# A change to a kernel

A Trainium2 kernel in raw Bass. Each change is traced through the code before it is run; then its result is given, and at the end why.

## The inputs

From the reference program:

~~~python
kernel_name = 'mk_conv_seq_d2_conv_nchw64_dc40f8'
~~~

The reference program's inputs, by name, type and shape:

~~~text
x: float32 [4, 64, 80, 80]
L0_conv_mask: float32 [1, 1, 80, 80]
L1_conv_mask: float32 [1, 1, 80, 80]
~~~

## The kernel

This version passes the check below. Parts that the changes do not touch are left out, as marked.

~~~python
from contextlib import ExitStack
import concourse.bass as bass
from concourse import mybir
F32 = mybir.dt.float32
F16 = mybir.dt.float16
ALU = mybir.AluOpType
ACT = mybir.ActivationFunctionType
AX = mybir.AxisListType
LAYERS, IMAGES, C, SIDE = 2, 4, 64, 80
UNITS = LAYERS * IMAGES
HALF = SIDE // 2
STRIPS, TILES = 3, 14
PITCH = HALF + 2
TW = STRIPS * PITCH
FROWS = TILES + 2
FLEN = FROWS * TW + 4
WRAP = 2 * PITCH
CLEN = TILES * TW + WRAP
GLEN = TW + CLEN
CHUNKS = [(0, 4), (4, 4), (8, 3), (11, 3)]
NK = len(CHUNKS)
ZSCALE = 4096.0
BIG = 1.0e30
FREE = 2
ZFREE = 4
SFREE = 4
EXP_AND_LN = 6
def contextual_attention(nc, x, mask0, mask1, ident, valid, out):
    mid = nc.dram_tensor("mid", (IMAGES, C, SIDE, SIDE), F32, kind="Internal").ap()
    with ExitStack() as ctx:
        def sb(name, shape, dt):
            return ctx.enter_context(nc.sbuf_tensor(name, shape, dt))
        def ps(name, shape):
            return ctx.enter_context(nc.psum_tensor(name, shape, F32))
        def sem(name):
            return ctx.enter_context(nc.semaphore(name))
        G = sb("G", [TW, TILES * GLEN], F32)
        HL = sb("HL", [128, FLEN], F16)
        LH = sb("LH", [128, FLEN], F16)
        H1 = sb("H1", [128, FLEN], F16)
        HV = sb("HV", [128, FLEN], F16)
        XP = sb("XP", [128, TILES * STRIPS, 2 * PITCH], F32)
        Bh = sb("Bh", [TW, TILES * 2 * 128], F16)
        Bl = sb("Bl", [TW, TILES * 2 * 128], F16)
        SQ = sb("SQ", [128, FLEN], F32)
        RB = sb("RB", [TW, TILES * TW], F32)
        BC = sb("BC", [TW, CLEN], F32)
        SH = sb("SH", [TW, SFREE, 4 * TW], F32)
        SHJ = sb("SHJ", [TW, 4 * TW], F32)
        Z = sb("Z", [TW, FREE, 4 * TW], F32)
        Zh = sb("Zh", [TW, ZFREE, 4 * TW], F16)
        Zl = sb("Zl", [TW, ZFREE, 4 * TW], F16)
        BX = sb("BX", [128, FROWS * TW], F32)
        S = BX[0:TW, 0:FREE * 4 * TW].rearrange("p (r n) -> p r n", r=FREE)
        OSB = BX[:, FREE * 4 * TW:].rearrange("p (s w) -> p s w", w=2 * PITCH)
        idn = sb("idn", [128, 128], F32)
        ones = sb("ones", [128, 1], F32)
# ... lines 58 to 62 left out
        nsq = sb("nsq", [TW, TILES], F32)
# ... lines 64 to 68 left out
        R = sb("R", [TW, TILES], F32)
        RA = sb("RA", [TW, UNITS * TILES], F32)
# ... lines 71 to 81 left out
        psM = ps("psM", [128, FREE, 512])
        const_in = sem("const_in")
        cleared = sem("cleared")
        mask_in = sem("mask_in")
        mask_step = sem("mask_step")
        mask_cols = sem("mask_cols")
        mask_ready = sem("mask_ready")
        x_in = sem("x_in")
        h_inner = sem("h_inner")
        h_made = sem("h_made")
        l_inner = sem("l_inner")
        l_made = sem("l_made")
        f_in = sem("f_in")
        box_step = sem("box_step")
        norm_cols = sem("norm_cols")
        r_step = sem("r_step")
        root_made = sem("root_made")
        r_psum = sem("r_psum")
        r_rows = sem("r_rows")
        blk_psum = sem("blk_psum")
# ... lines 102 to 106 left out
        act_gate = sem("act_gate")
        dve_gate = sem("dve_gate")
        pe_gate = sem("pe_gate")
        sp_gate = sem("sp_gate")
        pool_gate = sem("pool_gate")
        neg_made = sem("neg_made")
        s_read = sem("s_read")
# ... lines 114 to 127 left out
        z_used = sem("z_used")
        o_read = sem("o_read")
        stored = sem("stored")
        NB = NK * TILES
        GROUPS = 4
        PAIRS = TILES // 2
        CLEARED = 10
        BOX_STEPS = 5
        R_STEPS = 7
        LSE_STEPS = 6
        def cols(k, wrap=True):
            s0, n = CHUNKS[k]
            return (s0 + 1) * TW, n * TW + (WRAP if wrap and k == NK - 1 else 0)
        def out_parts(k):
            s0, n = CHUNKS[k]
            for j in range(STRIPS):
                q = [TILES * j + s for s in range(s0, s0 + n + (k == NK - 1)) if s > 0 or j == 0]
                for a in range(2):
                    rows = [r for r in q if 1 - a <= r <= HALF - a]
                    if rows:
                        yield a, j, rows[0] - TILES * j - s0, len(rows), rows[0] - 1 + a
        def pair_of(k, i):
            return (i + PAIRS - 2) % PAIRS if k == NK - 1 else i
        def block_groups(i):
            return [g for g in (2 * i, 2 * i + 1) if g < PAIRS]
        N_OUT = [len(list(out_parts(k))) for k in range(NK)]
        N_X = 6
        N_F = 6
        block = ctx.enter_context(nc.Block())
        @block.sync
        def _(sp):
            sp.dma_start(idn[:, :], ident).then_inc(const_in, 16)
            sp.dma_start(vld[:, :], valid).then_inc(const_in, 16)
            for layer, m in enumerate((mask0, mask1)):
                sp.dma_start(G[layer:layer + 1, 0:SIDE * SIDE],
                             m.rearrange("o c h w -> (o c) (h w)")).then_inc(mask_in, 16)
            def load_image(src):
                for a in range(2):
                    rows = src.rearrange("c (h two) w -> two c h w", two=2)[1 - a]
                    v = XP[64 * a:64 * a + 64, :, :].rearrange("p (t j) w -> p j t w", j=STRIPS)
                    for j in range(STRIPS):
                        lo, hi = max(TILES * j, 1 - a), min(TILES * (j + 1), HALF + 1 - a)
                        h = lo - 1 + a
                        sp.dma_start(v[:, j, lo - TILES * j:hi - TILES * j, 1:1 + SIDE],
                                     rows[:, h:h + hi - lo, :]).then_inc(x_in, 16)
            def lay_out_features(u):
                sp.wait_ge(h_made, 2 * (u + 1))
                sp.wait_ge(l_made, 2 * (u + 1))
                up, n = slice(64, 128), FLEN
                for dst, src in ((HL[0:64, :], LH[up, :]), (LH[0:64, :], HL[up, :]),
                                 (H1[0:64, :], LH[up, :]), (H1[up, 0:n - 1], LH[up, 1:n]),
                                 (HV[0:64, :], LH[up, :]), (HV[up, 0:n - TW], LH[up, TW:n])):
                    sp.dma_start(dst, src).then_inc(f_in, 16)
            def store_chunk(u, k, dst):
                sp.wait_ge(o_read, (u * NK + k + 1) * 2 + 2 * FREE)
                v = OSB[:, :, :].rearrange("p (s j) w -> p j s w", j=STRIPS)
                for a, j, s, n, h in out_parts(k):
                    rows = dst.rearrange("c (h two) w -> two c h w", two=2)[1 - a]
                    sp.dma_start(rows[:, h:h + n, :],
                                 v[64 * a:64 * a + 64, j, s:s + n, 1:1 + SIDE]).then_inc(stored, 16)
            def shift(u, k, t, slot):
                c0, n = cols(k)
                i = (u * NK + k) * TILES + t
                sp.wait_ge(y_made, i + 1)
                sp.wait_ge(y1_made, i + 1)
                sp.dma_start(SH[1:TW, slot, 1:n], G[0:TW - 1, bass.ds(t * GLEN + c0, n - 1)]).then_inc(sh_in[slot], 16)
            def shift_strip(u, k):
                c0, n = cols(k)
                c = u * NK + k
                sp.wait_ge(y1_made, (c + 1) * TILES + SFREE)
                sp.sem_inc(sp_gate, 1)
                sp.wait_ge(z_made, c * TILES + 1)
                above = (TILES - 1) * GLEN + c0 - TW
                sp.dma_start(SHJ[PITCH:TW, 0:n], G[0:TW - PITCH, above:above + n]).then_inc(shj_in, 16)
            def free_image(u):
                sp.wait_ge(h_inner, u + 1)
                sp.wait_ge(l_inner, u + 1)
                sp.wait_ge(box_step, u * BOX_STEPS + 1)
                sp.sem_inc(sp_gate, 1)
                sp.wait_ge(blk_psum, (u + 1) * PAIRS)
            def unit(u, dst, more, image):
                for k in range(NK):
                    with sp.Fori(0, PAIRS // 2) as i:
                        for t in range(4):
                            shift(u, k, 4 * i + t, (2 * k + t) % SFREE)
                    for t in (TILES - 2, TILES - 1):
                        shift(u, k, t, (2 * k + t) % SFREE)
                    if k == 0 and more:
                        lay_out_features(u + 1)
                    if k >= 1:
                        store_chunk(u, k - 1, dst)
                    shift_strip(u, k)
                store_chunk(u, NK - 1, dst)
                if image is not None:
                    free_image(u + 1)
                    sp.wait_ge(stored, (u + 1) * sum(N_OUT) * 16 + 16)
                    load_image(image)
            def one(tensor, b):
                return tensor[bass.ds(b, 1)].rearrange("o c h w -> (o c) h w")
            sp.sem_inc(stored, 16)
            sp.wait_ge(cleared, CLEARED)
            load_image(x[0])
            lay_out_features(0)
# ... lines 231 to 240 left out
            unit(UNITS - 1, out[IMAGES - 1], False, None)
            sp.wait_ge(stored, (UNITS * sum(N_OUT) + 1) * 16)
        @block.tensor
        def _(pe):
            pe.sem_inc(z_used, ZFREE)
            pe.wait_ge(const_in, 32)
            pe.wait_ge(cleared, CLEARED)
            pe.wait_ge(mask_step, 6)
            for t in range(TILES):
                last = pe.matmul(psM[0:TW, 0, 2 * t:2 * t + 2], SQ[0:LAYERS, t * TW:(t + 1) * TW],
                                 idn[0:LAYERS, 0:LAYERS], start=True, stop=True)
            last.then_inc(mask_cols, 1)
            pe.wait_ge(mask_ready, 1)
            def norms(u):
                pe.wait_ge(box_step, (u + 1) * BOX_STEPS)
                pe.wait_ge(lse_rows, u * GROUPS + 1)
                for t in range(TILES):
                    for dy in range(3):
                        last = pe.matmul(psM[0:TW, 0, t:t + 1], BX[64:128, (t + dy) * TW:(t + dy + 1) * TW],
                                         ones[64:128, :], start=(dy == 0), stop=(dy == 2))
                last.then_inc(norm_cols, 1)
            def spread(u, col, made, read, start=0):
                for g in range(GROUPS):
                    if g >= 2:
                        pe.wait_ge(read, u * GROUPS + g - 1 + start)
                    for t in range(4 * g, min(4 * g + 4, TILES)):
                        last = pe.matmul(psM[0:TW, g % 2, (t % 4) * TW:(t % 4 + 1) * TW],
                                         col[:, t:t + 1].to_broadcast([TW, TW]), idn[0:TW, 0:TW],
                                         start=True, stop=True)
                    last.then_inc(made, 1)
            def block_group(u, g):
                if g == 0:
                    pe.wait_ge(r_rows, (u + 1) * GROUPS)
                if g >= 2:
                    pe.wait_ge(blk_l, u * PAIRS + g - 1)
                for t in (2 * g, 2 * g + 1):
                    for b in range(2):
                        xt = XP[:, t * STRIPS:(t + 1) * STRIPS, :].rearrange("p r w -> p (r w)")[:, b:2 * TW:2]
                        o = (t % 2 * 2 + b) * 128
                        last = pe.transpose(psM[0:TW, g % 2, o:o + 128], xt, idn[:, :])
                last.then_inc(blk_psum, 1)
            TERMS = [(HL, LH, dy, dx) for dy in range(3) for dx in range(3)]
            TERMS += [(H1, H1, dy, 0) for dy in range(3)]
            TERMS += [(HV, HV, 0, 2), (HL, HL, 2, 2)]
            def score_tile(u, k, t, par, at):
                s0, w = CHUNKS[k]
                stored = 0
                if isinstance(t, int):
                    first = s0 if s0 % 2 == 0 else s0 - 1
                    stored = w if t < s0 else max(0, t // 2 * 2 - s0) if t < s0 + w else 0
                    if stored and (t == first + 2 or (k == NK - 1 and at == 0)):
                        pe.wait_ge(g_read, (u * NK + k) * TILES + at + FREE)
                pe.wait_ge(g_read, (u * NK + k) * TILES + at + 1)
                for i in range(stored):
# ... lines 295 to 297 left out
                for i, (st, mv, dy, dx) in enumerate(TERMS if n else ()):
                    lo = (s0 + stored + dy) * TW + dx
                    last = pe.matmul(psG[0:TW, par, stored * TW:w * TW], st[:, bass.ds((t + dy) * TW + dx, TW)],
                                     mv[:, lo:lo + n], start=(i == 0), stop=(i == len(TERMS) - 1))
                last.then_inc(g_ready, 1)
            def paste_tile(u, k, t, par, order, first=False, end=False):
                n = cols(k)[1]
                z = (u * NK + k) * TILES + order
                pe.wait_ge(zl_made, z + 1 + FREE)
                for b in range(2):
                    for i, (w, m) in enumerate(((Bh, Zh), (Bl, Zh), (Bh, Zl))):
                        last = pe.matmul(psO[:, k % 2, b, 0:n],
                                         w[:, bass.ds((2 * t + b) * 128, 128)], m[:, par, 0:n],
                                         start=first and i == 0, stop=end and i == 2)
                last.then_inc(z_used, 1)
            def step(u, z, v, b, more=True):
                if z is not None:
                    pe.wait_ge(o_read, (u * NK + z + 1) * 2)
                def pair(i, odd):
                    first, end = isinstance(i, int) and i == 0, isinstance(i, int) and i == PAIRS - 1
                    if b is not None:
                        for par in range(FREE):
                            score_tile(v, b, 2 * pair_of(b, i) + par, par, 2 * i + par)
                    if z is not None:
                        slot = 2 * ((z + odd) % 2)
                        paste_tile(u, z, 2 * i + 1, slot, 2 * i, first=first)
                        paste_tile(u, z, 0 if end else 2 * i + 2, slot + 1, 2 * i + 1, end=end)
                    if z is None and b == NK - 1:
                        for g in block_groups(i):
                            block_group(v, g)
                lone = 2 if b is None else min(PAIRS - 1, (sum(CHUNKS[b]) + 3) // 4 * 2)
                for i in range(lone):
                    pair(i, i % 2)
                if lone < PAIRS - 1:
                    with pe.Fori(lone // 2, PAIRS // 2) as i:
                        pair(2 * i, 0)
                        pair(2 * i + 1, 1)
                if z == 0 and more:
                    scales(v)
                pair(PAIRS - 1, 0)
            def scales(v):
                pe.wait_ge(r_step, (v + 1) * R_STEPS)
                spread(v, R, r_psum, r_rows)
            def log_sums(v):
                pe.wait_ge(lse_dve, (v + 1) * LSE_STEPS)
                pe.wait_ge(blk_l, (v + 1) * PAIRS)
                spread(v, lse, lse_psum, lse_rows, 1)
            def unit(u, more):
                if more:
                    norms(u + 1)
                for k in range(NK + 1 if more else NK):
                    if k == 1 and more:
                        pe.wait_ge(f_in, (u + 2) * N_F * 16)
                    step(u, k if k < NK else None, u + 1, k - 1 if k >= 1 and more else None, more)
                if more:
                    log_sums(u + 1)
            norms(0)
            scales(0)
            pe.wait_ge(f_in, N_F * 16)
            for k in range(NK):
                step(0, None, 0, k)
# ... lines 359 to 363 left out
        def _(act):
# ... lines 365 to 371 left out
            def high_features(u):
                act.wait_ge(x_in, (u + 1) * N_X * 16)
                if not (isinstance(u, int) and u == 0):
                    act.wait_ge(f_in, u * N_F * 16)
                    act.wait_ge(g_ready, u * NB)
                act.activation(LH[64:128, TW:TW * (TILES + 1)].rearrange("p (r w) -> p r w", w=PITCH)[:, :, 1:1 + HALF],
                               XP[64:128, :, 1:1 + SIDE:2], ACT.Copy).then_inc(h_inner, 1)
                act.wait_ge(h_inner, u + 1)
                act.activation(LH[64:128, PITCH:TW], LH[64:128, TILES * TW:TILES * TW + 2 * PITCH],
                               ACT.Copy).then_inc(h_made, 1)
                act.activation(LH[64:128, (TILES + 1) * TW:(TILES + 1) * TW + 2 * PITCH], LH[64:128, TW + PITCH:2 * TW],
                               ACT.Copy).then_inc(h_made, 1)
            def read_rows(u, g, rows, made, read):
                act.wait_ge(made, u * GROUPS + g + 1)
                n = min(4, TILES - 4 * g) * TW
                act.activation(rows[:, 4 * g * TW:4 * g * TW + n], psM[0:TW, g % 2, 0:n], ACT.Copy).then_inc(read, 1)
            def high_blocks(u, g):
                if g == 0:
                    act.wait_ge(z_used, u * NB + ZFREE)
                act.wait_ge(blk_psum, u * PAIRS + g + 1)
                act.activation(Bh[:, g * 512:(g + 1) * 512], psM[0:TW, g % 2, :], ACT.Copy).then_inc(blk_h, 1)
            def score_pair(u, k, j):
                c0, n = cols(k, False)
                c = (u * NK + k) * TILES
                for par in range(FREE if k < NK - 1 else 0):
                    t = 2 * j + par
                    act.wait_ge(max_made, c + t + 1)
                    if par == 0 and not (isinstance(u, int) and u == 0):
                        act.wait_ge(z_made, c + t + 1 - NB + TILES + 2)
                    act.activation(G[:, bass.ds(t * GLEN + c0, n)], psG[0:TW, par, 0:n], ACT.Copy).then_inc(g_read, 1)
                act.wait_ge(neg_made, (u * NK + k) * PAIRS + j + 1)
                for par in range(FREE):
# ... lines 404 to 408 left out
                    for m, e in enumerate(parts):
                        last = act.activation(e, e, ACT.Exp, bias=nm[:, bass.ds(k * TILES + t, 1)],
                                              accum_out=sg[:, bass.ds((k + m) * TILES + t, 1)])
                    last.then_inc(s_read, 1)
            def softmax_tile(u, k, t):
                c0, n = cols(k)
                i = (u * NK + k) * TILES + t
                act.wait_ge(arg_made, i + 2)
                act.sem_inc(act_gate, 1)
                y = G[:, bass.ds(t * GLEN + c0, n)]
                act.activation(y, y, ACT.Exp, bias=nb[:, bass.ds(u * TILES + t, 1)]).then_inc(y_made, 1)
            def high_pair(u, k, i, odd):
                n = cols(k)[1]
                z = (u * NK + k) * TILES + 2 * i
                slot = 2 * ((k + odd) % 2)
                act.wait_ge(z_used, z + 2)
                for j in range(2):
                    act.wait_ge(z_made, z + j + 2)
                    act.activation(Zh[:, slot + j, 0:n], Z[:, j, 0:n], ACT.Copy, scale=ZSCALE).then_inc(zh_made, 1)
            def read_out(u, k):
                c = u * NK + k
                n = cols(k)[1]
                act.wait_ge(z_used, (c + 1) * TILES + ZFREE)
                act.wait_ge(stored, (u * sum(N_OUT) + sum(N_OUT[:k]) + 1) * 16)
                for b in range(2):
                    act.activation(OSB[:, 0:n // PITCH, b:b + 2 * HALF + 1:2],
                                   psO[:, k % 2, b, 0:n].rearrange("p (s w) -> p s w", w=PITCH)[:, :, 0:HALF + 1],
                                   ACT.Copy, scale=0.25 / ZSCALE).then_inc(o_read, 1)
            def step(u, z, v, b, more=True):
                if z is None:
                    if b < NK - 1:
                        with act.Fori(0, PAIRS) as i:
                            score_pair(v, b, i)
                        return
                    for i in range(PAIRS):
                        score_pair(v, b, i)
                        for g in block_groups(i):
                            high_blocks(v, g)
                    return
                def pair(i, odd):
                    end = isinstance(i, int) and i == PAIRS - 1
                    if not end:
                        high_pair(u, z, i + 1, odd + 1)
                    elif z + 1 < NK:
                        high_pair(u, z + 1, 0, 0)
                    if z + 1 < NK:
                        softmax_tile(u, z + 1, 2 * i)
                        softmax_tile(u, z + 1, 2 * i + 1)
                    if b is not None:
                        score_pair(v, b, i)
                with act.Fori(0, PAIRS // 2 - 1) as i:
                    pair(2 * i, 0)
                    pair(2 * i + 1, 1)
                if z == 0 and more:
                    scales(v)
                pair(PAIRS - 3, 0)
                pair(PAIRS - 2, 1)
                if z == 0 and more:
                    for g in range(GROUPS):
                        read_rows(v, g, RB, r_psum, r_rows)
                pair(PAIRS - 1, 0)
                read_out(u, z)
            def scales(v):
                act.wait_ge(r_step, v * R_STEPS + 1)
                act.activation(lnn[:, :], nsq[:, :], ACT.Ln).then_inc(root_made, 1)
                act.wait_ge(root_made, 2 * v + 1)
                act.activation(root[:, :], lnn[:, :], ACT.Exp, scale=0.5).then_inc(root_made, 1)
            def log_sums(v):
                act.wait_ge(lse_dve, v * LSE_STEPS + 2)
                act.activation(ed[:, :], df[:, :], ACT.Exp).then_inc(lse_act, 1)
                act.wait_ge(lse_dve, v * LSE_STEPS + 4)
                act.activation(lns[:, :], tot[:, :], ACT.Ln).then_inc(lse_act, 1)
            def unit(u, more):
                for t in range(TILES):
                    if t % 2 == 0 and t // 2 < GROUPS:
                        read_rows(u, t // 2, BC, lse_psum, lse_rows)
                    if t == 2 * GROUPS:
                        act.wait_ge(lse_rows, (u + 1) * GROUPS + 1)
                        act.activation(BC[:, TILES * TW:CLEN], BC[:, PITCH:TW], ACT.Copy).then_inc(lse_wrap, 1)
                    if t == TILES - 4 and more:
                        high_features(u + 1)
                    softmax_tile(u, 0, t)
                high_pair(u, 0, 0, 0)
                for k in range(NK + 1 if more else NK):
                    step(u, k if k < NK else None, u + 1, k - 1 if k >= 1 and more else None, more)
                if more:
                    log_sums(u + 1)
            act.wait_ge(cleared, CLEARED)
            high_features(0)
            scales(0)
            for g in range(GROUPS):
                read_rows(0, g, RB, r_psum, r_rows)
            for k in range(NK):
                step(0, None, 0, k)
            log_sums(0)
            with act.Fori(0, UNITS - 1) as u:
                unit(u, True)
            unit(UNITS - 1, False)
        def box_sums(eng, p0, p1, step, base):
            wide, tall = (TILES + 2) * TW, TILES * TW
            sq, bx = SQ[p0:p1, :], BX[p0:p1, :]
            eng.tensor_tensor(bx[:, 0:wide], sq[:, 0:wide], sq[:, 1:wide + 1], ALU.add).then_inc(step, 1)
            eng.wait_ge(step, base + 1)
            eng.tensor_tensor(bx[:, 0:wide], bx[:, 0:wide], sq[:, 2:wide + 2], ALU.add).then_inc(step, 1)
            eng.wait_ge(step, base + 2)
            eng.tensor_tensor(sq[:, 0:tall], bx[:, 0:tall], bx[:, TW:TW + tall], ALU.add).then_inc(step, 1)
            eng.wait_ge(step, base + 3)
            eng.tensor_tensor(sq[:, 0:tall], sq[:, 0:tall], bx[:, 2 * TW:2 * TW + tall], ALU.add).then_inc(step, 1)
        @block.vector
        def _(dve):
            for tile, value in ((XP[:, :, :], 0.0), (HL[:, :].bitcast(F32), 0.0), (LH[:, :].bitcast(F32), 0.0),
                                (H1[:, :].bitcast(F32), 0.0), (HV[:, :].bitcast(F32), 0.0), (ones[:, :], 1.0),
                                (SH[:, :, :], 0.0), (SHJ[:, :], 0.0)):
                dve.memset(tile, value).then_inc(cleared, 1)
            dve.sem_inc(zl_made, FREE)
            dve.sem_inc(arg_made, 1)
            dve.sem_inc(z_made, 1)
            dve.memset(SQ[0:LAYERS, :], 0.0).then_inc(mask_step, 1)
            dve.wait_ge(mask_in, 32)
            dve.wait_ge(mask_step, 1)
            m = G[0:LAYERS, 0:SIDE * SIDE].rearrange("p (h w) -> p h w", w=SIDE)
            f = SQ[0:LAYERS, 0:FROWS * TW].rearrange("p (r j w) -> p j r w", j=STRIPS, w=PITCH)
            for j in range(STRIPS):
                lo, hi = max(TILES * j - 1, 0), min(TILES * j + TILES + 1, HALF)
                r = lo - (TILES * j - 1)
                last = dve.tensor_copy(f[:, j, r:r + hi - lo, 1:1 + HALF], m[:, 2 * lo:2 * hi:2, 0:SIDE:2])
            last.then_inc(mask_step, 1)
            dve.wait_ge(mask_step, 2)
            box_sums(dve, 0, LAYERS, mask_step, 2)
            dve.memset(G[:, :].rearrange("p (t c) -> p t c", c=GLEN)[:, :, 0:TW], 0.0)
            dve.wait_ge(mask_cols, 1)
            dve.wait_ge(const_in, 32)
            dve.tensor_scalar(mmc[:, :, :], psM[0:TW, 0, 0:LAYERS * TILES].rearrange("p (t l) -> p l t", l=LAYERS),
                              0.0, None, ALU.is_equal).then_inc(mask_ready, 1)
            dve.wait_ge(mask_ready, 1)
            for layer in range(LAYERS):
                last = dve.tensor_tensor(mmc[:, layer, :], mmc[:, layer, :], vld[:, :], ALU.mult)
            last.then_inc(mask_ready, 1)
            dve.wait_ge(mask_ready, 2)
            for u in range(UNITS):
                at = slice(u * TILES, (u + 1) * TILES)
                dve.tensor_scalar(mm20[:, at], mmc[:, u // IMAGES, :], 20.0, None, ALU.mult).then_inc(mask_ready, 1)
                dve.tensor_scalar(nb[:, at], mmc[:, u // IMAGES, :], -1.0, BIG, ALU.add, ALU.mult).then_inc(mask_ready, 1)
            dve.tensor_scalar(big[:, :], vld[:, :], -2.0 * BIG, BIG, ALU.mult, ALU.add).then_inc(mask_ready, 1)
            dve.wait_ge(mask_ready, 2 + 2 * UNITS + 1)
            def low_features(u):
                dve.wait_ge(h_inner, u + 1)
                inner = lambda a: a[64:128, TW:TW * (TILES + 1)].rearrange("p (r w) -> p r w", w=PITCH)[:, :, 1:1 + HALF]
                dve.tensor_tensor(inner(HL), XP[64:128, :, 1:1 + SIDE:2], inner(LH), ALU.subtract).then_inc(l_inner, 1)
                dve.wait_ge(l_inner, u + 1)
                dve.tensor_copy(HL[64:128, PITCH:TW], HL[64:128, TILES * TW:TILES * TW + 2 * PITCH]).then_inc(l_made, 1)
                dve.tensor_copy(HL[64:128, (TILES + 1) * TW:(TILES + 1) * TW + 2 * PITCH],
                                HL[64:128, TW + PITCH:2 * TW]).then_inc(l_made, 1)
            def squared_norms(u):
                dve.wait_ge(norm_cols, u + 1)
                dve.tensor_scalar(nsq[:, :], psM[0:TW, 0, 0:TILES], 1e-8, None, ALU.max).then_inc(r_step, 1)
            def scales(u):
                at = u * R_STEPS
                dve.wait_ge(root_made, 2 * (u + 1))
                dve.reciprocal(rcp[:, :], root[:, :]).then_inc(r_step, 1)
                dve.wait_ge(r_step, at + 2)
                dve.tensor_tensor(quo[:, :], nsq[:, :], rcp[:, :], ALU.mult).then_inc(r_step, 1)
                dve.wait_ge(r_step, at + 3)
                dve.tensor_tensor(nrm2[:, :], quo[:, :], root[:, :], ALU.add).then_inc(r_step, 1)
                dve.wait_ge(r_step, at + 4)
                dve.reciprocal(rcp[:, :], nrm2[:, :]).then_inc(r_step, 1)
                dve.wait_ge(r_step, at + 5)
                mm = mm20[:, bass.ds(u * TILES, TILES)]
                dve.tensor_tensor(R[:, :], rcp[:, :], mm, ALU.mult).then_inc(r_step, 1)
                dve.tensor_tensor(RA[:, bass.ds(u * TILES, TILES)], rcp[:, :], mm, ALU.mult).then_inc(r_step, 1)
            def low_blocks(u, g):
                dve.wait_ge(blk_h, u * PAIRS + g + 1)
                at = slice(g * 512, (g + 1) * 512)
                dve.tensor_tensor(Bl[:, at], psM[0:TW, g % 2, :], Bh[:, at], ALU.subtract).then_inc(blk_l, 1)
            def score_pair(u, k, j):
                s0, w = CHUNKS[k]
                n = w * TW
                c = (u * NK + k) * TILES
                for par in range(FREE):
                    dve.wait_ge(g_ready, c + 2 * j + par + 1)
                    dve.wait_ge(s_read, c + 2 * j + par + 1)
                    dve.sem_inc(dve_gate, 1)
                    dve.tensor_tensor_reduce(S[:, par, 0:n], psG[0:TW, par, 0:n], RB[:, s0 * TW:s0 * TW + n], 1.0, 0.0,
                                             ALU.mult, ALU.max, mx[:, par:par + 1]).then_inc(max_made, 1)
                dve.wait_ge(max_made, c + 2 * j + 2)
                dve.tensor_scalar(nm[:, bass.ds(k * TILES + 2 * pair_of(k, j), 2)], mx[:, :], -1.0, None, ALU.mult).then_inc(neg_made, 1)
                if k == NK - 1:
                    for par in range(FREE):
                        at = (2 * pair_of(k, j) + par) * GLEN + cols(k)[0]
                        dve.tensor_copy(G[:, bass.ds(at, n)], psG[0:TW, par, 0:n]).then_inc(g_read, 1)
            def log_sums(u):
                at = u * LSE_STEPS
                by_tile = lambda a: a.rearrange("p (k t) -> p t k", t=TILES)
                dve.wait_ge(s_read, (u + 1) * NB + FREE)
                last = slice((NK - 1) * TILES, NK * TILES)
                dve.tensor_reduce(nM[:, :], by_tile(nm[:, :]), AX.X, ALU.min).then_inc(lse_dve, 1)
                dve.tensor_tensor(sg[:, last], sg[:, last], sg[:, NK * TILES:], ALU.add)
                dve.wait_ge(lse_dve, at + 1)
                dve.tensor_tensor(df[:, :].rearrange("p (k t) -> p k t", t=TILES),
                                  nM[:, :].unsqueeze(1).to_broadcast([TW, NK, TILES]),
                                  nm[:, :].rearrange("p (k t) -> p k t", t=TILES), ALU.subtract).then_inc(lse_dve, 1)
                dve.wait_ge(lse_act, u * 2 + 1)
                dve.tensor_tensor(df[:, :], ed[:, :], sg[:, 0:NK * TILES], ALU.mult).then_inc(lse_dve, 1)
                dve.wait_ge(lse_dve, at + 3)
                dve.tensor_reduce(tot[:, :], by_tile(df[:, :]), AX.X, ALU.add).then_inc(lse_dve, 1)
                dve.wait_ge(lse_act, u * 2 + 2)
                dve.tensor_tensor(tot[:, :], lns[:, :], nM[:, :], ALU.subtract).then_inc(lse_dve, 1)
                dve.wait_ge(lse_dve, at + 5)
                dve.tensor_tensor(lse[:, :], tot[:, :], big[:, :], ALU.max).then_inc(lse_dve, 1)
            def argument(u, k, t):
                c0, n = cols(k)
                g = G[:, bass.ds(t * GLEN + c0, n)]
                dve.scalar_tensor_tensor(out=g, in0=g, scalar=RA[:, bass.ds(u * TILES + t, 1)], in1=BC[:, c0 - TW:c0 - TW + n],
                                         op0=ALU.mult, op1=ALU.subtract).then_inc(arg_made, 1)
            def sum_pair(u, k, i):
                c0, n = cols(k)
                c = u * NK + k
                end = isinstance(i, int) and i == PAIRS - 1
                dve.wait_ge(y1_made, c * TILES + (TILES if end else 2 * i + 3) + SFREE)
                dve.wait_ge(zh_made, c * TILES + 2 * i + FREE)
                dve.wait_ge(zl_made, c * TILES + 2 * i + FREE)
                for j in range(2):
                    t = 0 if end and j == 1 else 2 * i + 1 + j
                    if end and j == 1:
                        dve.wait_ge(shj_in, (c + 1) * 16)
                        above = SHJ[:, 0:n]
                    else:
                        above = G[:, bass.ds((t - 1) * GLEN + c0 - TW, n)]
                    dve.tensor_tensor(Z[:, j, 0:n], G[:, bass.ds(t * GLEN + c0, n)], above, ALU.add).then_inc(z_made, 1)
            def low_pair(u, k, i, odd):
                n = cols(k)[1]
                slot = 2 * ((k + odd) % 2)
                for j in range(2):
                    dve.wait_ge(zh_made, (u * NK + k) * TILES + 2 * i + j + 1 + FREE)
                    dve.scalar_tensor_tensor(out=Zl[:, slot + j, 0:n], in0=Z[:, j, 0:n], scalar=ZSCALE,
                                             in1=Zh[:, slot + j, 0:n], op0=ALU.mult, op1=ALU.subtract).then_inc(zl_made, 1)
            def step(u, z, v, b, more=True):
                if z is None:
                    if b < NK - 1:
                        with dve.Fori(0, PAIRS) as i:
                            score_pair(v, b, i)
                        return
                    for i in range(PAIRS):
                        score_pair(v, b, i)
                        for g in block_groups(i):
                            low_blocks(v, g)
                    return
                def pair(i, odd):
                    end = isinstance(i, int) and i == PAIRS - 1
                    low_pair(u, z, i, odd)
                    if isinstance(i, int):
                        if not end:
                            sum_pair(u, z, i + 1)
                        elif z + 1 < NK:
                            sum_pair(u, z + 1, 0)
                    else:
                        sum_pair(u, z, i + 1)
                    if z + 1 < NK:
                        argument(u, z + 1, 2 * i)
                        argument(u, z + 1, 2 * i + 1)
                    if b is not None:
                        score_pair(v, b, i)
                with dve.Fori(0, PAIRS // 2 - 1) as i:
                    pair(2 * i, 0)
                    pair(2 * i + 1, 1)
                if z == 0 and more:
                    squared_norms(v)
                pair(PAIRS - 3, 0)
                if z == 0 and more:
                    scales(v)
                pair(PAIRS - 2, 1)
                pair(PAIRS - 1, 0)
            def unit(u, more):
                dve.wait_ge(lse_rows, u * GROUPS + 2)
                dve.wait_ge(wrap_made, u + 1)
                dve.sem_inc(dve_gate, 1)
                for t in range(TILES):
                    argument(u, 0, t)
                sum_pair(u, 0, 0)
                if more:
                    low_features(u + 1)
                dve.wait_ge(lse_wrap, u + 1)
                dve.sem_inc(dve_gate, 1)
                for k in range(NK + 1 if more else NK):
                    if k == 1 and more:
                        dve.wait_ge(r_rows, (u + 2) * GROUPS)
                        dve.sem_inc(dve_gate, 1)
                    step(u, k if k < NK else None, u + 1, k - 1 if k >= 1 and more else None, more)
                if more:
                    log_sums(u + 1)
# ... lines 699 to 708 left out
            unit(UNITS - 1, False)
        @block.gpsimd
        def _(pool):
            for tile in (SQ[64:128, :], BX[64:128, :]):
                pool.memset(tile, 0.0).then_inc(cleared, 1)
            pool.sem_inc(y1_made, SFREE)
            def squares(u):
                at = u * BOX_STEPS
                if not (isinstance(u, int) and u == 0):
                    pool.wait_ge(norm_cols, u)
                pool.wait_ge(x_in, (u + 1) * N_X * 16)
                pool.sem_inc(pool_gate, 1)
                f = XP[64:128, :, 1:1 + SIDE:2]
                pool.tensor_tensor(SQ[64:128, TW:TW * (TILES + 1)].rearrange("p (r w) -> p r w", w=PITCH)[:, :, 1:1 + HALF],
                                   f, f, ALU.mult).then_inc(box_step, 1)
                pool.wait_ge(box_step, at + 1)
                pool.sem_inc(pool_gate, 1)
                pool.tensor_copy(SQ[64:128, PITCH:TW], SQ[64:128, TILES * TW:TILES * TW + 2 * PITCH]).then_inc(box_step, 1)
                pool.tensor_copy(SQ[64:128, (TILES + 1) * TW:(TILES + 1) * TW + 2 * PITCH],
                                 SQ[64:128, TW + PITCH:2 * TW]).then_inc(box_step, 1)
                wide = FROWS * TW
                sq, bx = SQ[64:128, :], BX[64:128, :]
                pool.wait_ge(box_step, at + 3)
                if not (isinstance(u, int) and u == 0):
                    pool.wait_ge(s_read, u * NB + FREE)
                    pool.sem_inc(pool_gate, 1)
                pool.tensor_tensor(bx[:, 0:wide], sq[:, 0:wide], sq[:, 1:wide + 1], ALU.add).then_inc(box_step, 1)
                pool.wait_ge(box_step, at + 4)
                pool.tensor_tensor(bx[:, 0:wide], bx[:, 0:wide], sq[:, 2:wide + 2], ALU.add).then_inc(box_step, 1)
            def wrap(u):
                pool.wait_ge(g_read, u * NB + TILES + FREE)
                pool.sem_inc(pool_gate, 1)
                g = G[:, :].rearrange("p (t c) -> p t c", c=GLEN)
                pool.tensor_copy(g[:, :, GLEN - WRAP:GLEN], g[:, :, TW + PITCH:2 * TW]).then_inc(wrap_made, 1)
            def sum_y1(u, k, t, j, i):
                c0, n = cols(k)
                slot = (2 * k + j) % SFREE
                pool.wait_ge(sh_in[slot], (u * (NB // SFREE) + (k * TILES + j) // SFREE + i + 1) * 16)
                g = G[:, bass.ds(t * GLEN + c0, n)]
                pool.tensor_tensor(g, g, SH[:, slot, 0:n], ALU.add).then_inc(y1_made, 1)
            def unit(u, more, image):
                for k in range(NK):
                    with pool.Fori(0, PAIRS // 2) as i:
                        for j in range(4):
                            sum_y1(u, k, 4 * i + j, j, i)
                    for j in range(2):
                        sum_y1(u, k, TILES - 2 + j, j, PAIRS // 2)
                if more:
                    pool.wait_ge(y1_made, (u + 1) * NB + SFREE)
                    pool.wait_ge(z_made, (u + 1) * NB + 1)
                    wrap(u + 1)
                if image:
                    pool.wait_ge(wrap_made, u + 2)
                    squares(u + 2)
                    pool.wait_ge(box_step, (u + 3) * BOX_STEPS)
                    pool.sem_inc(pool_gate, 1)
            pool.wait_ge(cleared, CLEARED)
            squares(0)
            pool.wait_ge(box_step, BOX_STEPS)
            pool.sem_inc(pool_gate, 1)
            wrap(0)
            pool.wait_ge(wrap_made, 1)
            squares(1)
            pool.wait_ge(box_step, 2 * BOX_STEPS)
            pool.sem_inc(pool_gate, 1)
            with pool.Fori(0, UNITS - 2) as u:
                unit(u, True, True)
            unit(UNITS - 2, True, False)
            unit(UNITS - 1, False, False)
def kernel(x, L0_conv_mask, L1_conv_mask):
# ... lines 779 to 791 left out
    ins = [nc.dram_tensor(n, a.shape, mybir.dt.from_np(a.dtype), kind="ExternalInput").ap() for n, a in arrays.items()]
    out = nc.dram_tensor("out", (IMAGES, C, SIDE, SIDE), F32, kind="ExternalOutput").ap()
# ... lines 794 to 796 left out
~~~

## The check

Each version is built for the chip and then run in the instruction-level simulator with its race detector on. The run must end, and the outputs must be finite and agree with the reference within bounds. A version can fail by a data race, a semaphore race, a deadlock, NaN or inf, wrong values, a read of memory that it has not written, or a refusal by the build. The simulator fills memory that was never written with NaN and refuses most reads of bytes that still belong to an earlier tile.

## Change 1, to the kernel above

~~~diff
--- before.py
+++ after.py
@@ -14,6 +14,7 @@
 TW = STRIPS * PITCH
 FROWS = TILES + 2
 FLEN = FROWS * TW + 4
+HT = TILES // 2
 WRAP = 2 * PITCH
 CLEN = TILES * TW + WRAP
 GLEN = TW + CLEN
@@ -92,6 +93,7 @@
         l_inner = sem("l_inner")
         l_made = sem("l_made")
         f_in = sem("f_in")
+        sq_made = sem("sq_made")
         box_step = sem("box_step")
         norm_cols = sem("norm_cols")
         r_step = sem("r_step")
@@ -131,8 +133,9 @@
         NB = NK * TILES
         GROUPS = 4
         PAIRS = TILES // 2
-        CLEARED = 10
-        BOX_STEPS = 5
+        CLEARED = 11
+        SQ_STEPS = 4
+        BOX_STEPS = 2
         R_STEPS = 7
         LSE_STEPS = 6
         def cols(k, wrap=True):
@@ -202,7 +205,8 @@
             def free_image(u):
                 sp.wait_ge(h_inner, u + 1)
                 sp.wait_ge(l_inner, u + 1)
-                sp.wait_ge(box_step, u * BOX_STEPS + 1)
+                sp.sem_inc(sp_gate, 1)
+                sp.wait_ge(sq_made, (u + 1) * SQ_STEPS)
                 sp.sem_inc(sp_gate, 1)
                 sp.wait_ge(blk_psum, (u + 1) * PAIRS)
             def unit(u, dst, more, image):
@@ -250,14 +254,15 @@
                 last = pe.matmul(psM[0:TW, 0, 2 * t:2 * t + 2], SQ[0:LAYERS, t * TW:(t + 1) * TW],
                                  idn[0:LAYERS, 0:LAYERS], start=True, stop=True)
             last.then_inc(mask_cols, 1)
-            pe.wait_ge(mask_ready, 1)
+            pe.wait_ge(mask_ready, 2)
             def norms(u):
                 pe.wait_ge(box_step, (u + 1) * BOX_STEPS)
                 pe.wait_ge(lse_rows, u * GROUPS + 1)
                 for t in range(TILES):
+                    p0, row = (0, t) if t < HT else (64, t - HT)
                     for dy in range(3):
-                        last = pe.matmul(psM[0:TW, 0, t:t + 1], BX[64:128, (t + dy) * TW:(t + dy + 1) * TW],
-                                         ones[64:128, :], start=(dy == 0), stop=(dy == 2))
+                        last = pe.matmul(psM[0:TW, t // HT, row:row + 1], BX[p0:p0 + 64, (row + dy) * TW:(row + dy + 1) * TW],
+                                         ones[p0:p0 + 64, :], start=(dy == 0), stop=(dy == 2))
                 last.then_inc(norm_cols, 1)
             def spread(u, col, made, read, start=0):
                 for g in range(GROUPS):
@@ -326,8 +331,12 @@
                         for g in block_groups(i):
                             block_group(v, g)
                 lone = 2 if b is None else min(PAIRS - 1, (sum(CHUNKS[b]) + 3) // 4 * 2)
+                if z == 0 and more:
+                    lone = 4
                 for i in range(lone):
                     pair(i, i % 2)
+                if z == 0 and more:
+                    norms(v)
                 if lone < PAIRS - 1:
                     with pe.Fori(lone // 2, PAIRS // 2) as i:
                         pair(2 * i, 0)
@@ -343,8 +352,6 @@
                 pe.wait_ge(blk_l, (v + 1) * PAIRS)
                 spread(v, lse, lse_psum, lse_rows, 1)
             def unit(u, more):
-                if more:
-                    norms(u + 1)
                 for k in range(NK + 1 if more else NK):
                     if k == 1 and more:
                         pe.wait_ge(f_in, (u + 2) * N_F * 16)
@@ -381,6 +388,16 @@
                                ACT.Copy).then_inc(h_made, 1)
                 act.activation(LH[64:128, (TILES + 1) * TW:(TILES + 1) * TW + 2 * PITCH], LH[64:128, TW + PITCH:2 * TW],
                                ACT.Copy).then_inc(h_made, 1)
+            def squares(u):
+                act.wait_ge(x_in, (u + 1) * N_X * 16)
+                if not (isinstance(u, int) and u == 0):
+                    act.wait_ge(box_step, u * BOX_STEPS)
+                act.sem_inc(act_gate, 1)
+                for p, at, strip, n in ((0, TW, 0, (HT + 1) * STRIPS), (64, 0, (HT - 1) * STRIPS, (HT + 1) * STRIPS),
+                                        (0, PITCH, (TILES - 1) * STRIPS, STRIPS - 1),
+                                        (64, (HT + 1) * TW, 1, STRIPS - 1)):
+                    act.activation(SQ[p:p + 64, at:at + n * PITCH].rearrange("p (r w) -> p r w", w=PITCH)[:, :, 1:1 + HALF],
+                                   XP[64:128, strip:strip + n, 1:1 + SIDE:2], ACT.Square).then_inc(sq_made, 1)
             def read_rows(u, g, rows, made, read):
                 act.wait_ge(made, u * GROUPS + g + 1)
                 n = min(4, TILES - 4 * g) * TW
@@ -459,9 +476,9 @@
                 with act.Fori(0, PAIRS // 2 - 1) as i:
                     pair(2 * i, 0)
                     pair(2 * i + 1, 1)
+                pair(PAIRS - 3, 0)
                 if z == 0 and more:
                     scales(v)
-                pair(PAIRS - 3, 0)
                 pair(PAIRS - 2, 1)
                 if z == 0 and more:
                     for g in range(GROUPS):
@@ -473,37 +490,42 @@
                 act.activation(lnn[:, :], nsq[:, :], ACT.Ln).then_inc(root_made, 1)
                 act.wait_ge(root_made, 2 * v + 1)
                 act.activation(root[:, :], lnn[:, :], ACT.Exp, scale=0.5).then_inc(root_made, 1)
-            def log_sums(v):
+            def log_sums(v, image):
                 act.wait_ge(lse_dve, v * LSE_STEPS + 2)
                 act.activation(ed[:, :], df[:, :], ACT.Exp).then_inc(lse_act, 1)
                 act.wait_ge(lse_dve, v * LSE_STEPS + 4)
                 act.activation(lns[:, :], tot[:, :], ACT.Ln).then_inc(lse_act, 1)
-            def unit(u, more):
+                if image:
+                    squares(v + 1)
+            def unit(u, more, image):
                 for t in range(TILES):
                     if t % 2 == 0 and t // 2 < GROUPS:
                         read_rows(u, t // 2, BC, lse_psum, lse_rows)
                     if t == 2 * GROUPS:
                         act.wait_ge(lse_rows, (u + 1) * GROUPS + 1)
                         act.activation(BC[:, TILES * TW:CLEN], BC[:, PITCH:TW], ACT.Copy).then_inc(lse_wrap, 1)
-                    if t == TILES - 4 and more:
+                    if t == 6 and more:
                         high_features(u + 1)
                     softmax_tile(u, 0, t)
                 high_pair(u, 0, 0, 0)
                 for k in range(NK + 1 if more else NK):
                     step(u, k if k < NK else None, u + 1, k - 1 if k >= 1 and more else None, more)
                 if more:
-                    log_sums(u + 1)
+                    log_sums(u + 1, image)
             act.wait_ge(cleared, CLEARED)
+            act.wait_ge(mask_ready, 1)
+            squares(0)
             high_features(0)
             scales(0)
             for g in range(GROUPS):
                 read_rows(0, g, RB, r_psum, r_rows)
             for k in range(NK):
                 step(0, None, 0, k)
-            log_sums(0)
-            with act.Fori(0, UNITS - 1) as u:
-                unit(u, True)
-            unit(UNITS - 1, False)
+            log_sums(0, True)
+            with act.Fori(0, UNITS - 2) as u:
+                unit(u, True, True)
+            unit(UNITS - 2, True, False)
+            unit(UNITS - 1, False, False)
         def box_sums(eng, p0, p1, step, base):
             wide, tall = (TILES + 2) * TW, TILES * TW
             sq, bx = SQ[p0:p1, :], BX[p0:p1, :]
@@ -518,11 +540,12 @@
         def _(dve):
             for tile, value in ((XP[:, :, :], 0.0), (HL[:, :].bitcast(F32), 0.0), (LH[:, :].bitcast(F32), 0.0),
                                 (H1[:, :].bitcast(F32), 0.0), (HV[:, :].bitcast(F32), 0.0), (ones[:, :], 1.0),
-                                (SH[:, :, :], 0.0), (SHJ[:, :], 0.0)):
+                                (SH[:, :, :], 0.0), (SHJ[:, :], 0.0), (SQ[0:64, :], 0.0)):
                 dve.memset(tile, value).then_inc(cleared, 1)
             dve.sem_inc(zl_made, FREE)
             dve.sem_inc(arg_made, 1)
             dve.sem_inc(z_made, 1)
+            dve.wait_ge(cleared, CLEARED)
             dve.memset(SQ[0:LAYERS, :], 0.0).then_inc(mask_step, 1)
             dve.wait_ge(mask_in, 32)
             dve.wait_ge(mask_step, 1)
@@ -537,20 +560,21 @@
             box_sums(dve, 0, LAYERS, mask_step, 2)
             dve.memset(G[:, :].rearrange("p (t c) -> p t c", c=GLEN)[:, :, 0:TW], 0.0)
             dve.wait_ge(mask_cols, 1)
+            dve.memset(SQ[0:LAYERS, :], 0.0).then_inc(mask_ready, 1)
             dve.wait_ge(const_in, 32)
             dve.tensor_scalar(mmc[:, :, :], psM[0:TW, 0, 0:LAYERS * TILES].rearrange("p (t l) -> p l t", l=LAYERS),
                               0.0, None, ALU.is_equal).then_inc(mask_ready, 1)
-            dve.wait_ge(mask_ready, 1)
+            dve.wait_ge(mask_ready, 2)
             for layer in range(LAYERS):
                 last = dve.tensor_tensor(mmc[:, layer, :], mmc[:, layer, :], vld[:, :], ALU.mult)
             last.then_inc(mask_ready, 1)
-            dve.wait_ge(mask_ready, 2)
+            dve.wait_ge(mask_ready, 3)
             for u in range(UNITS):
                 at = slice(u * TILES, (u + 1) * TILES)
                 dve.tensor_scalar(mm20[:, at], mmc[:, u // IMAGES, :], 20.0, None, ALU.mult).then_inc(mask_ready, 1)
                 dve.tensor_scalar(nb[:, at], mmc[:, u // IMAGES, :], -1.0, BIG, ALU.add, ALU.mult).then_inc(mask_ready, 1)
             dve.tensor_scalar(big[:, :], vld[:, :], -2.0 * BIG, BIG, ALU.mult, ALU.add).then_inc(mask_ready, 1)
-            dve.wait_ge(mask_ready, 2 + 2 * UNITS + 1)
+            dve.wait_ge(mask_ready, 3 + 2 * UNITS + 1)
             def low_features(u):
                 dve.wait_ge(h_inner, u + 1)
                 inner = lambda a: a[64:128, TW:TW * (TILES + 1)].rearrange("p (r w) -> p r w", w=PITCH)[:, :, 1:1 + HALF]
@@ -561,7 +585,7 @@
                                 HL[64:128, TW + PITCH:2 * TW]).then_inc(l_made, 1)
             def squared_norms(u):
                 dve.wait_ge(norm_cols, u + 1)
-                dve.tensor_scalar(nsq[:, :], psM[0:TW, 0, 0:TILES], 1e-8, None, ALU.max).then_inc(r_step, 1)
+                dve.tensor_scalar(nsq[:, :].rearrange("p (h t) -> p h t", t=HT), psM[0:TW, :, 0:HT], 1e-8, None, ALU.max).then_inc(r_step, 1)
             def scales(u):
                 at = u * R_STEPS
                 dve.wait_ge(root_made, 2 * (u + 1))
@@ -671,12 +695,12 @@
                 with dve.Fori(0, PAIRS // 2 - 1) as i:
                     pair(2 * i, 0)
                     pair(2 * i + 1, 1)
+                pair(PAIRS - 3, 0)
                 if z == 0 and more:
                     squared_norms(v)
-                pair(PAIRS - 3, 0)
+                pair(PAIRS - 2, 1)
                 if z == 0 and more:
                     scales(v)
-                pair(PAIRS - 2, 1)
                 pair(PAIRS - 1, 0)
             def unit(u, more):
                 dve.wait_ge(lse_rows, u * GROUPS + 2)
@@ -684,9 +708,9 @@
                 dve.sem_inc(dve_gate, 1)
                 for t in range(TILES):
                     argument(u, 0, t)
-                sum_pair(u, 0, 0)
                 if more:
                     low_features(u + 1)
+                sum_pair(u, 0, 0)
                 dve.wait_ge(lse_wrap, u + 1)
                 dve.sem_inc(dve_gate, 1)
                 for k in range(NK + 1 if more else NK):
@@ -712,29 +736,16 @@
             for tile in (SQ[64:128, :], BX[64:128, :]):
                 pool.memset(tile, 0.0).then_inc(cleared, 1)
             pool.sem_inc(y1_made, SFREE)
-            def squares(u):
-                at = u * BOX_STEPS
+            def row_sums(u):
+                n = (HT + 2) * TW
                 if not (isinstance(u, int) and u == 0):
                     pool.wait_ge(norm_cols, u)
-                pool.wait_ge(x_in, (u + 1) * N_X * 16)
+                    pool.wait_ge(s_read, u * NB + FREE)
+                pool.wait_ge(sq_made, (u + 1) * SQ_STEPS)
                 pool.sem_inc(pool_gate, 1)
-                f = XP[64:128, :, 1:1 + SIDE:2]
-                pool.tensor_tensor(SQ[64:128, TW:TW * (TILES + 1)].rearrange("p (r w) -> p r w", w=PITCH)[:, :, 1:1 + HALF],
-                                   f, f, ALU.mult).then_inc(box_step, 1)
-                pool.wait_ge(box_step, at + 1)
-                pool.sem_inc(pool_gate, 1)
-                pool.tensor_copy(SQ[64:128, PITCH:TW], SQ[64:128, TILES * TW:TILES * TW + 2 * PITCH]).then_inc(box_step, 1)
-                pool.tensor_copy(SQ[64:128, (TILES + 1) * TW:(TILES + 1) * TW + 2 * PITCH],
-                                 SQ[64:128, TW + PITCH:2 * TW]).then_inc(box_step, 1)
-                wide = FROWS * TW
-                sq, bx = SQ[64:128, :], BX[64:128, :]
-                pool.wait_ge(box_step, at + 3)
-                if not (isinstance(u, int) and u == 0):
-                    pool.wait_ge(s_read, u * NB + FREE)
-                    pool.sem_inc(pool_gate, 1)
-                pool.tensor_tensor(bx[:, 0:wide], sq[:, 0:wide], sq[:, 1:wide + 1], ALU.add).then_inc(box_step, 1)
-                pool.wait_ge(box_step, at + 4)
-                pool.tensor_tensor(bx[:, 0:wide], bx[:, 0:wide], sq[:, 2:wide + 2], ALU.add).then_inc(box_step, 1)
+                pool.tensor_tensor(BX[:, 0:n], SQ[:, 0:n], SQ[:, 1:n + 1], ALU.add).then_inc(box_step, 1)
+                pool.wait_ge(box_step, u * BOX_STEPS + 1)
+                pool.tensor_tensor(BX[:, 0:n], BX[:, 0:n], SQ[:, 2:n + 2], ALU.add).then_inc(box_step, 1)
             def wrap(u):
                 pool.wait_ge(g_read, u * NB + TILES + FREE)
                 pool.sem_inc(pool_gate, 1)
@@ -759,16 +770,16 @@
                     wrap(u + 1)
                 if image:
                     pool.wait_ge(wrap_made, u + 2)
-                    squares(u + 2)
+                    row_sums(u + 2)
                     pool.wait_ge(box_step, (u + 3) * BOX_STEPS)
                     pool.sem_inc(pool_gate, 1)
             pool.wait_ge(cleared, CLEARED)
-            squares(0)
+            row_sums(0)
             pool.wait_ge(box_step, BOX_STEPS)
             pool.sem_inc(pool_gate, 1)
             wrap(0)
             pool.wait_ge(wrap_made, 1)
-            squares(1)
+            row_sums(1)
             pool.wait_ge(box_step, 2 * BOX_STEPS)
             pool.sem_inc(pool_gate, 1)
             with pool.Fori(0, UNITS - 2) as u:
~~~

### Trace

1. Diff in order. Constants: `HT = 7`. New semaphore `sq_made`. `CLEARED` 10→11, `SQ_STEPS = 4`, `BOX_STEPS` 5→2. `free_image` waits on `sq_made`. PE waits `mask_ready` 2. `norms` reads both halves of BX into psM banks 0 and 1, and moves from the start of `unit` into step z=0 after four pairs. ACT gains `squares` (SQ, XP, `sq_made`) at the start and in `log_sums`; ACT `scales` and `high_features` move. DVE clears SQ[0:64], waits `cleared`, re-clears SQ[0:2] after the mask, renumbers `mask_ready`, reads two psM banks in `squared_norms`, and moves that, `scales` and `low_features`. Pool's `squares` becomes `row_sums` over 128 partitions.

2. Counts. `cleared`: DVE now has 9 memsets, Pool 2, total 11. `mask_ready`: memset 1, `is_equal` 2, multiply 3, then 2*8 and 1, which matches `3 + 2 * UNITS + 1`. `box_step`: two Pool instructions, so 2. `sq_made`: four activations, so 4. `r_step`: one in `squared_norms`, six in `scales`, still 7. All agree.

3. Geometry, with TW=126 and PITCH=42. Lower half: SQ[0:64, 126:1134] takes 24 strips, tiles 0..7, as rows 1..8. Row 0 gets strips 39,40 at columns 42..126, which is what the removed `SQ[64:128, PITCH:TW]` copy put there. Upper half: columns 0..1008 take strips 18..41, tiles 6..13, as rows 0..7; row 8 starts at 1008 and gets strips 1,2. Tile 7 has row=0 and sums local rows 0,1,2 = tiles 6,7,8. Tile 13 has row=6 and sums rows 6,7,8 = tiles 12, 13 and the wrapped row. Tile 0 sums rows 0,1,2 of the lower half. The mapping is right.

4. Is every byte that `row_sums` reads written? It reads SQ[:, 0:1136], with n = 9*126 = 1134. SQ[64:128] is cleared by Pool, SQ[0:64] by DVE before `cleared` 11. The mask dirties SQ[0:2]; `dve.memset(SQ[0:LAYERS, :], 0.0)` follows `dve.wait_ge(mask_cols, 1)`, so PE has finished with it, and ACT starts only after `act.wait_ge(mask_ready, 1)`. Only DVE increments `mask_ready`, and its queue is FIFO with the memset first. Padding columns stay zero. PE then reads BX up to (6+2+1)*126 = 1134, all written.

5. Operand legality. ACT reads XP at partition 64 and writes SQ at 0: both are aligned starts and the pattern's partition step is one row. Shapes are 24×40 or 2×40 on each side. `ACT.Square` with the exp-and-ln set: the Trainium skill on ScalarE says cheap functions fill every set, names relu, copy, identity and abs, and lists square among the 1-ULP functions; it does not list square in this set explicitly, and the table-load lines are left out. A small residue remains. Pool touches SBUF only. DVE reads psM[0:126, 0:2, 0:7] into nsq viewed as 2×7, one PSUM input.

6. PE now has K=64 matmuls from row tiles 0 and 64. Could they write one bank at once? `psM[0:TW, t // HT, ...]` sends row tile 0 to bank 0 and row tile 64 to bank 1. The Trainium skill on PSUM warns of exactly that collision within one bank; separate banks avoid it. Within a bank each three-term group ends before the next start flag. Matmuls complete in program order, so the single `norm_cols` increment covers both banks.

7. Is bank 1 free when `norms(v)` writes it? `pe.wait_ge(lse_rows, u * GROUPS + 1)`, for v=1, needs 5: the initial credit implied by the wait plus four reads, group 3 (bank 1) included. Blocks were finished by the `blk_l` wait before the lse spread. After `norms`, PE `scales` waits for `r_step` (v+1)*7, beyond DVE's read of both banks.

8. BX overlap with S (partitions 0..125, columns 0..1007). `row_sums(u+2)` waits `s_read` (u+2)*56+2, all earlier scores. The next S writes, `score_pair(u+2, 0, …)` in unit u+1, follow DVE's wait on `r_rows` (u+3)*4, which follows `norms(u+2)`. Ordered.

9. BX overlap with OSB (columns 1008..1133). Pool no longer waits `x_in`; could it overwrite output still being stored? It waits `sq_made` (u+3)*4, ACT's `squares(u+2)` waits `x_in` (u+3)*96, and SP loads that image only after `stored` for all of unit u. The chain holds. In the other direction, `norms(u+2)` now runs inside step z=0, before `read_out(u+1, 0)` writes OSB. That activation waits for `z_used` of the whole chunk; the last pastes come after `norms` on PE and complete in order. Ordered.

10. SQ and XP reuse. `squares(u)` waits `box_step` u*2, so both Pool reads of the previous SQ are done. Reloading XP waits `sq_made` (u+2)*4 in `free_image(u+1)`, plus `h_inner`, `l_inner` and `blk_psum`. The box sum no longer reads XP.

11. Deadlock at the end of a unit: ACT blocks in `log_sums` on `x_in`. SP needs `h_inner`, `l_inner`, `squares(u+1)`, `blk_psum` (u+2)*7 and the last store. ACT's `read_out(u,3)` and block copies come before `log_sums`; PE's transposes come before its lse spread. Nothing SP needs lies after ACT's wait. Pool's wait on `sq_made` precedes only the next unit's sums. Squares 0, 1, and u+2 for u=0..5 give 8 images; Pool's row sums match.

12. Deadlock in step z=0. PE: pairs 0..3, norms, Fori(2,3) for pairs 4,5, scales, pair 6. DVE: pair 4, `squared_norms`, pair 5, `scales`, pair 6. ACT: pair 4, `scales`, pair 5, `read_rows`, pair 6. ACT's pair 4 calls `high_pair` 5 and needs `z_used` base+12, with credit 4 that is 8 pastes, pairs 0..3, before norms. DVE pair 5 needs Zh of pair 5, made in ACT's pair 4, before ACT's `scales`. ACT pair 5 needs 10 pastes (PE pair 4, from low pair 4) and Z from DVE pair 5. PE pair 5 uses low pair 5, then waits for DVE's `scales`, fed by ACT's `root_made`. No cycle.

13. The moved features: ACT issues `high_features(u+1)` at t=6 after four row reads; all DVE arguments precede `low_features`, so ACT can reach it. `sum_pair(u,0,0)` waits behind it, but ACT needs Z only in `high_pair` after the t loop. LH and HL are guarded by `f_in` and `g_ready`. At startup ACT waits DVE, DVE waits PE's mask columns, and PE needs only clears and mask DMAs.

14. Lines 231–240, 365–371 and 699–708, and parts of score_pair, score_tile and kernel, are left out. The riskiest access is the 128-partition BX write beside OSB stores, closed by `sq_made` through `x_in` to `stored`. The only residue is Square in the active table set. A pass is forecast.

Verdict before the run: it passes the check (chance of passing: 87 in 100).

### Result

The version passed the check.

## Why change 1 passed

A near version failed with a data race:

~~~text
RaceCondition: Single-core race (core 0)
WRITE(SQ) without proper synchronization with prior op WRITE(SQ) which is DVE instruction #9, but this WRITE is only synchronized with DVE instructions through #0.
Prior Instruction I-9076 : DVE Memset out=[dt.float32@SQ_set:[[2020, 64], [1, 2020]]] mode=Const constant=0  update:S[cleared]++1
Current Instruction I-9080 : DVE Memset out=[dt.float32@SQ_set:[[2020, 2], [1, 2020]]] mode=Const constant=0  update:S[mask_step]++1
~~~

From that version to this one:

~~~diff
--- before.py
+++ after.py
@@ -206,4 +206,5 @@
                 sp.wait_ge(h_inner, u + 1)
                 sp.wait_ge(l_inner, u + 1)
+                sp.sem_inc(sp_gate, 1)
                 sp.wait_ge(sq_made, (u + 1) * SQ_STEPS)
                 sp.sem_inc(sp_gate, 1)
@@ -261,5 +262,5 @@
                     p0, row = (0, t) if t < HT else (64, t - HT)
                     for dy in range(3):
-                        last = pe.matmul(psM[0:TW, 0, t:t + 1], BX[p0:p0 + 64, (row + dy) * TW:(row + dy + 1) * TW],
+                        last = pe.matmul(psM[0:TW, t // HT, row:row + 1], BX[p0:p0 + 64, (row + dy) * TW:(row + dy + 1) * TW],
                                          ones[p0:p0 + 64, :], start=(dy == 0), stop=(dy == 2))
                 last.then_inc(norm_cols, 1)
@@ -545,4 +546,5 @@
             dve.sem_inc(arg_made, 1)
             dve.sem_inc(z_made, 1)
+            dve.wait_ge(cleared, CLEARED)
             dve.memset(SQ[0:LAYERS, :], 0.0).then_inc(mask_step, 1)
             dve.wait_ge(mask_in, 32)
@@ -584,5 +586,5 @@
             def squared_norms(u):
                 dve.wait_ge(norm_cols, u + 1)
-                dve.tensor_scalar(nsq[:, :], psM[0:TW, 0, 0:TILES], 1e-8, None, ALU.max).then_inc(r_step, 1)
+                dve.tensor_scalar(nsq[:, :].rearrange("p (h t) -> p h t", t=HT), psM[0:TW, :, 0:HT], 1e-8, None, ALU.max).then_inc(r_step, 1)
             def scales(u):
                 at = u * R_STEPS
~~~

The easiest place to break was the start of the vector program. Change 1 adds a ninth clear, `(SQ[0:64, :], 0.0)`, and the old `dve.memset(SQ[0:LAYERS, :], 0.0).then_inc(mask_step, 1)` rewrites partitions 0 and 1 of it. Between them stands `dve.wait_ge(cleared, CLEARED)`. Nine vector and two Pool memsets are the only 11 increments of `cleared`, so the value 11 proves the ninth has completed. Pool's two memsets stand before its own wait, so the new wait closes no cycle.

The near version lacks that line; its other differing lines, the `sp_gate` increment and the split of the norms over two `psM` banks, do not touch `SQ`. Its message names the pair: the 64-partition memset with `S[cleared]++1`, then the 2-partition memset with `S[mask_step]++1`, synchronized with DVE only through #0. The deciding rule comes from the message: overlapping writes to `SQ` on the vector engine need a completed wait between them; queue order does not count. In the kernel before the change the clears counted in `cleared` covered only partitions 64 to 127 of `SQ`, by Pool, so they did not overlap the mask memset.

Both writes store zero, so harm on a chip is unlikely; not run.

The second clear of `SQ[0:LAYERS, :]` follows `dve.wait_ge(mask_cols, 1)`, which PE raises only after `mask_step` 6, hence after all box sums.

The trace in hindsight. The forecast was right. One statement in step 13 is false as written: at startup PE needs more than clears and mask DMAs, since it also waits for `const_in` 32 and for DVE's `mask_step` 6; neither closes a cycle, so the conclusion stands. The trace closed most risks, but not the one the near run hit: step 1 lists that DVE "waits `cleared`", and step 4 relies on both clears of SQ without asking what orders the ninth memset before the first mask memset. Recounted and correct: `cleared` 9 + 2 = 11, columns up to 1134 and 1136, `z_used` base+12 with credit 4 giving 8 pastes, eight images squared. Step 7's credit on `lse_rows` was inferred from the wait, its increment not being printed. Step 5's doubt about Square in the active table set rested in part on left-out lines; the pass does not settle it for a chip. Steps 8, 9 and 12 carry the main ordering and deadlock arguments, and the pass agrees with them.

To carry over. When a change adds an initial clear of a buffer that the same engine already rewrites soon after, check for a wait on the clear's own completion before the overlapping write; the checker does not accept program order, even when both write zero.
